# A change to a kernel

A Trainium2 kernel in raw Bass. Each change is traced through the code before it is run; then its result is given, and at the end why.

## The inputs

From the reference program:

~~~python
kernel_name = 'mk_adj_preln_d2_adj_r2_2c888b'
_drawn_inputs = setup_inputs
def setup_inputs(seed: int=0):
    np.random.seed(seed)
    _w = jnp.asarray
    def _rec_inputs():
        import jax
        import jax.numpy as jnp
        _gk = jax.random.key(seed)
        x = -0.001003 + 1 * jax.random.normal(jax.random.fold_in(_gk, 1), (6144, 128), jnp.float32)
        _a = jax.random.bernoulli(jax.random.fold_in(_gk, 2), 0.000325521, (6144, 6144))
        adj = _a.astype(jnp.int32)
        return (x, adj)
    x, adj = _rec_inputs()
    def _L0_gnn_setup():
        import jax, jax.numpy as jnp
        import numpy as np
        M = 6144
        N = 6144
        D = 128
        TEMPERATURE = 0.07
        NEG_PAD = jnp.float32(-2 ** 32 + 1)
        key = jax.random.key(seed)
        k1, k2, k3, k4 = jax.random.split(key, 4)
        xx_anchor = jax.random.normal(k1, (M, D), dtype=jnp.float32)
        inp = jax.random.normal(k2, (N, D), dtype=jnp.float32)
        adj = (jax.random.uniform(k3, (M, N)) < 0.002).astype(jnp.int32)
        limit = jnp.sqrt(6.0 / (D + D)).astype(jnp.float32)
        weight = jax.random.uniform(k4, (D, D), minval=-limit, maxval=limit, dtype=jnp.float32)
        return {'xx_anchor': xx_anchor, 'input': inp, 'adj': adj, 'weight': weight}
    _L0_gnn_all = _L0_gnn_setup()
    _L0_gnn_in = {k: v for k, v in _L0_gnn_all.items() if k in ('input', 'weight')}
    del _L0_gnn_all
    def _L1_gnn_setup():
        import jax, jax.numpy as jnp
        import numpy as np
        N = 4096
        IN = 128
        OUT = 128
        THR = 0.0001
        ALPHA = 0.2
        NEG = -1000000000.0
        key = jax.random.key(seed)
        k1, k2, k3, k4 = jax.random.split(key, 4)
        inp = jax.random.normal(k1, (N, IN), jnp.float32)
        W = jax.random.normal(k2, (IN, OUT), jnp.float32) * (1.414 * np.sqrt(2.0 / (IN + OUT)))
        a = jax.random.normal(k3, (2 * OUT, 1), jnp.float32) * (1.414 * np.sqrt(2.0 / (2 * OUT + 1)))
        adj = jax.random.randint(k4, (N, N), 0, 2, jnp.int32)
        return {'input': inp, 'W': W, 'a': a, 'adj': adj, 'M': N}
    _L1_gnn_all = _L1_gnn_setup()
    _L1_gnn_in = {k: v for k, v in _L1_gnn_all.items() if k in ('W', 'a')}
    del _L1_gnn_all
    return {'x': x, 'adj': adj, 'L0_gnn_input': _L0_gnn_in['input'], 'L0_gnn_weight': _L0_gnn_in['weight'], 'L1_gnn_W': _L1_gnn_in['W'], 'L1_gnn_a': _L1_gnn_in['a']}
def setup_inputs(seed=0):
    import zlib
    import numpy as np
    out = dict(_drawn_inputs(seed))
    spreads = {}
    factors = {}
    for name, (base, spread) in spreads.items():
        noise = np.random.default_rng([zlib.crc32(name.encode()), seed]).standard_normal(out[name].shape)
        drawn = base * np.exp(spread * noise) if base else spread * noise
        out[name] = jnp.asarray(drawn.astype(out[name].dtype))
    for name, factor in factors.items():
        out[name] = (out[name] * factor).astype(out[name].dtype)
    return out
~~~

## The kernel

This version passes the check below. Parts that the changes do not touch are left out, as marked.

~~~python
import concourse.bass as bass
from concourse import mybir
import itertools
from contextlib import ExitStack
F32 = mybir.dt.float32
BF16 = mybir.dt.bfloat16
I32 = mybir.dt.int32
U32 = mybir.dt.uint32
U8 = mybir.dt.uint8
F8 = mybir.dt.float8e4
ALU = mybir.AluOpType
ACT = mybir.ActivationFunctionType
# ... lines 13 to 22 left out
class Chain:
# ... lines 24 to 29 left out
    def step(self):
        self.n += 1
        self.eng.sem_inc(self.sem, 1)
        self.eng.wait_ge(self.sem, self.n)
    def reset(self):
        self.eng.sem_clear(self.sem)
        self.n = 0
# ... lines 37 to 44 left out
def dense_path(nc, x, adj, inp, w0, w1, a, out):
# ... lines 46 to 54 left out
    with ExitStack() as ctx:
# ... lines 56 to 159 left out
        def attention(layer):
# ... lines 161 to 170 left out
            with nc.Block() as block:
# ... lines 172 to 187 left out
                def _(dve):
                    link = Chain(dve, chain)
                    with dve.Fori(0, T) as t:
# ... lines 191 to 201 left out
                        for c in range(NC):
                            cs = slice(c * C, (c + 1) * C)
                            if layer == 0:
                                dve.wait_ge(score_r, t * NC + (c + 1))
                                link.step()
# ... lines 207 to 247 left out
                        link.reset()
# ... lines 249 to 311 left out
        with nc.Block() as block:
            @block.vector
            def _(dve):
                link = Chain(dve, chain)
                with dve.Fori(0, T) as t:
# ... lines 317 to 321 left out
                    link.reset()
# ... lines 323 to 358 left out
def fast_path(nc, x, adj, inp, w0, w1, a, out, overflow):
# ... lines 360 to 362 left out
    SIZES = [B] * (T // B)
    PART = 16
    INP_AT = [8, 12, 16]
    NB = len(SIZES)
    FROM = [sum(SIZES[:b]) for b in range(NB)]
# ... lines 368 to 397 left out
    def rows_of(tensor, b, start=0):
        t0, size = FROM[b] - start, SIZES[b]
        return tensor[t0 * P:(t0 + size) * P, :].rearrange("(p j) d -> p j d", j=size)
    def table_of(b):
        g = FROM[b] * P // THIRD
        return rows_of(tables[g], b, g * THIRD // P)
    def last_of(g):
        return max(b for b in range(NB) if FROM[b] * P < (g + 1) * THIRD)
    ctx = ExitStack()
    with ctx:
# ... lines 408 to 532 left out
        ws_kept, mean_kept, inp_summed, no_row_r, RT_r = (sem(s) for s in (
            "ws_kept", "mean_kept", "inp_summed", "no_row_r", "RT_r"))
# ... lines 535 to 538 left out
        spread_r, spread_used = sem("spread_r"), sem("spread_used")
# ... lines 540 to 542 left out
        hid_r, hid_turned, hid_kept, h_r, h_kept, rec_r = (sem(s) for s in (
            "hid_r", "hid_turned", "hid_kept", "h_r", "h_kept", "rec_r"))
# ... lines 545 to 553 left out
        def tiles(b):
            return bass.ds(FROM[b], SIZES[b])
        def edges(b):
            return bass.ds(FROM[b] * G, SIZES[b] * G)
        def wait(eng, s, value):
            if value > 0:
                eng.wait_ge(s, value)
# ... lines 561 to 592 left out
        RPARTS = [sum((SIZES[k] * G + 3) // 4 for k in range(b)) for b in range(NB + 1)]
        def parts_of(b):
            return RPARTS[b + 1] - RPARTS[b]
# ... lines 596 to 598 left out
        def halves(j):
            return [b for b in range(NB) if FROM[b] // B == j]
# ... lines 601 to 606 left out
        with nc.Block() as block:
            @block.sync
            def _(sp):
                def store(b):
                    sp.wait_ge(rec_r, b + 1)
                    sp.dma_start(table_of(b), hs[:, b % 2, 0:SIZES[b], :]).then_inc(table_stored[b % 2], 16)
                for n in range(NB):
                    for u in range(SIZES[n]):
                        for third in range(G):
                            load = (FROM[n] + u) * G + third
                            wait(sp, signed, load - RING + 1)
# ... lines 618 to 640 left out
                def own(j):
                    for b in halves(j):
                        at = FROM[b] - j * B
# ... lines 644 to 655 left out
            def _(pool):
# ... lines 657 to 700 left out
                link.reset()
                def neighbours(b, first, last):
                    pool.wait_ge(idx_r, b + 1)
                    if b < NB - 1:
                        wait(pool, att_r, b - 1)
                    for e in range(first, last):
                        at = FROM[b] * G + e
# ... lines 708 to 752 left out
                records(0, FROM[NB - 1], T)
# ... lines 754 to 756 left out
            def _(act):
                link = Chain(act, act_chain)
                act.wait_ge(key_const, 1)
                def convert(n, c):
                    load = FROM[n] * G + c
                    act.wait_ge(adj_loaded[load % RING], (load // RING + 1) * 16)
                    wait(act, folded, load - SIGNS + 1)
                    nc.scalar.activation(sign[:, load % SIGNS, :], ring[:, load % RING, :], ACT.Sign, bias=half_c[:],
                                         scale=1.0, saturate=False).then_inc(signed, 1)
                def hidden_x(b):
                    act.wait_ge(ln_x_r, (FROM[b] + SIZES[b] - 1) // PART + 1)
                    wait(act, hx_turned, b)
                    for t in range(SIZES[b]):
                        tile = FROM[b] + t
                        last = nc.scalar.activation(hx[:, t, :], x_all[:, tile, :], ACT.Relu,
                                                    bias=shift_x[:, tile:tile + 1], scale=rstd_x[:, tile:tile + 1])
                    last.then_inc(hx_r, 1)
                def keep_turned_x(b):
                    act.wait_ge(hx_turned, b + 1)
                    wait(act, g_made, b)
                    nc.scalar.copy(hx_t[:, 0:SIZES[b]], cols(W0, b)).then_inc(hx_kept, 1)
                def keep_high(b):
                    act.wait_ge(g_made, b + 1)
                    wait(act, spread_r, FROM[b])
                    nc.scalar.copy(g3[:, 0, 0:SIZES[b]], cols(W0, b)).then_inc(g_high, 1)
                def keep_R(b):
                    for i in range(0, SIZES[b] * G, 4):
                        width = min(4, SIZES[b] * G - i)
                        act.wait_ge(R_made, RPARTS[b] + i // 4 + 1)
                        nc.scalar.copy(R_all[:, bass.ds(FROM[b] * G + i, width), :],
                                       one_hot_bank(i // 4)[:, 0:width * P].rearrange("p (e r) -> p e r", r=P),
                                       saturate=False).then_inc(R_r, 1)
                def keep_RT(b):
                    for i in range(0, SIZES[b] * G, 4):
                        width = min(4, SIZES[b] * G - i)
                        act.wait_ge(RT_made, RPARTS[b] + i // 4 + 1)
                        nc.scalar.copy(RT_all[:, bass.ds(FROM[b] * G + i, width), :],
                                       one_hot_bank(parts_of(b) + i // 4)[:, 0:width * P].rearrange("p (e r) -> p e r", r=P),
                                       saturate=False).then_inc(RT_r, 1)
                def keep_h(b):
                    act.wait_ge(h_r, b + 1)
                    wait(act, table_stored[b % 2], 16 * (b // 2))
                    nc.scalar.copy(hs[:, b % 2, 0:SIZES[b], 0:D], cols(W1, b)).then_inc(h_kept, 1)
                def exponent(b):
                    act.wait_ge(centred, b + 1)
                    nc.scalar.activation(ex[:, 0:SIZES[b]], sc[:, 0:SIZES[b]], ACT.Exp, bias=zero_c[:],
                                         scale=1.0 / TEMPERATURE).then_inc(ex_r, 1)
                def exponent_of_edges(b):
                    act.wait_ge(d_r, b + 1)
                    nc.scalar.activation(x_e[:, 0:SIZES[b] * G], d_e[:, 0:SIZES[b] * G], ACT.Exp, bias=zero_c[:],
                                         scale=1.0 / TEMPERATURE).then_inc(exp_e_r, 1)
                def hidden(b):
                    act.wait_ge(ln_r, b + 1)
                    wait(act, hid_turned, b)
                    for t in range(SIZES[b]):
                        last = nc.scalar.activation(hid[:, t, :], x_all[:, FROM[b] + t, :], ACT.Relu,
                                                    bias=shift[:, t:t + 1], scale=rstd[:, t:t + 1])
                    last.then_inc(hid_r, 1)
                def keep_turned(b):
# ... lines 816 to 827 stand in the diff
                    if 0 <= b4 < NB:
                        hidden(b4)
                    more(2)
                    if 0 <= b3 < NB:
                        exponent_of_edges(b3)
                    if 0 <= b4 < NB:
                        keep_turned(b4)
                    more(1)
                    if 0 <= b1 < NB:
                        hidden_x(b1)
                    if 0 <= b4 < NB:
                        keep_h(b4)
                    if 0 <= b2 < NB:
                        keep_high(b2)
                    more(6)
                    if 0 <= b1 < NB:
                        keep_R(b1)
                    more(1)
                    if 0 <= b1 < NB:
                        keep_RT(b1)
                        keep_turned_x(b1)
                    more(1)
                    if n == 0:
                        act.wait_ge(wt_r, 1)
                        nc.scalar.copy(w1_t[:], W0[:, 0:P]).then_inc(wt_kept, 1)
                        act.wait_ge(ws_r, 1)
                        nc.scalar.copy(w1_s[:], W0[:, P:P + 3]).then_inc(ws_kept, 1)
                    if n == 1:
                        act.wait_ge(mean_r, 1)
                        nc.scalar.mul(mean_b[:], W1[:, 0:D], 1.0 / N).then_inc(mean_kept, 1)
                def elu_parts(j):
                    wait(act, out_r, j - 1)
                    act.wait_ge(att2_r, j + 1)
                    nc.scalar.activation(zr[j % 2], quads(att2[j % 4]), ACT.Relu, bias=zero_c[:], scale=-1.0).then_inc(neg_r, 1)
                    act.wait_ge(neg_r, j + 1)
                    nc.scalar.activation(zr[j % 2], zr[j % 2], ACT.Exp, bias=zero_c[:], scale=-1.0).then_inc(e_r, 1)
                def scale_last_edges(i):
                    act.wait_ge(w_act_r, i + 1)
                    wait(act, att2_r, 2 * i)
                    for e in range(BG - BY_ACT, BG):
                        last = nc.scalar.activation(RTp2[1][:, e, :], RT_all[:, (2 * i + 1) * BG + e, :], ACT.Copy,
                                                    scale=w_act[:, e - BG + BY_ACT:e - BG + BY_ACT + 1])
                    last.then_inc(scaled_r, 1)
                def exponent2(i):
                    act.wait_ge(cen2, i + 1)
                    nc.scalar.activation(ex2, sc2, ACT.Exp, bias=zero_c[:], scale=1.0).then_inc(ex2_r, 1)
                def exponent2_of_edges(i):
# ... lines 875 to 888 left out
            def _(dve):
# ... lines 890 to 898 left out
                def find(b, u):
                    tile = FROM[b] + u
# ... lines 901 to 905 left out
                def decode(b):
                    q, size = b % 2, SIZES[b]
                    w = size * NKEY
                    dve.wait_ge(keys_used, FROM[b] + size)
# ... lines 910 to 921 left out
                def list_columns(b):
# ... lines 923 to 939 left out
                def spread_lists(b):
                    q, size = b % 2, SIZES[b]
                    ts(pen_all[:, tiles(b), :], above[:, 0, 0:size], -1.0, FAR, ALU.add, ALU.mult)
                    tt(over_list[:, 0:size], over_list[:, 0:size], lists[:, 0:size, SLOTS - 1], ALU.max)
                    ts(empty_all[:, tiles(b)], cum[:, 0, 0:size], 0.0, None, ALU.is_equal)
                    per_third = lists[:, 0:size].unsqueeze(2).broadcast_to([P, size, G, SLOTS])
                    link(copy(lists3[:, q, 0:size, :, 0:SLOTS], per_third))
                    link(tt(lists3[:, q, 0:size, :, SLOTS:2 * SLOTS], per_third, lists3[:, q, 0:size, :, 0:SLOTS],
                            ALU.subtract))
                def ends_of_rows(b):
                    q, size = b % 2, SIZES[b]
                    n_e = size * G
                    dve.wait_ge(pref_r, b + 1)
                    tt(below[:, 0:n_e], iota_b[:].unsqueeze(1).broadcast_to([P, n_e, P]),
                       SA[:, BG:BG + n_e].unsqueeze(2).broadcast_to([P, n_e, P]), ALU.is_lt).then_inc(below_r, 1)
                    tt(lists3[:, q, 0:size, :, 2 * SLOTS].rearrange("p b g -> p g b"),
                       SA[:, 0:n_e].rearrange("p (b g) -> p g b", g=G), cum[:, 1:G + 1, 0:size], ALU.subtract)
                    tt(over_end[:, 0:n_e], over_end[:, 0:n_e], SA[:, BG:BG + n_e], ALU.max).then_inc(lists3_r, 1)
                def columns_of_edges(b):
# ... lines 959 to 976 left out
                def record(b):
# ... lines 978 to 989 left out
                    tt(pieces[:, :, 2 * D + 2], dst_w[:, 0:size], pieces[:, :, 2 * D + 1], ALU.subtract).then_inc(rec_r, 1)
                def score(b):
                    n_e = SIZES[b] * G
                    dve.wait_ge(X_r[b], n_e * 16)
                    for t in range(SIZES[b]):
                        dve.wait_ge(spread_r, FROM[b] + t + 1)
                        for e in range(t * G, (t + 1) * G):
                            g = e - t * G
                            prod = spread_bank(t)[:, g * P:(g + 1) * P]
                            last = stt(prod, prod, 1.0, x_of(b)[:, e, :], ALU.mult, ALU.mult,
                                       accum_out=s_e[:, b % 2, e:e + 1])
                        last.then_inc(spread_used, 1)
                def pieces_of_scores(b):
                    n_e = SIZES[b] * G
                    s, parts = s_e[:, b % 2, 0:n_e], s3[:, 0:n_e]
                    dve.wait_ge(spread_used, FROM[b] + SIZES[b])
                    link(copy(parts[:, :, 0], s))
                    link(tt(s_w[:, 0:n_e], s, parts[:, :, 0], ALU.subtract))
                    link(copy(parts[:, :, 1], s_w[:, 0:n_e]))
                    link(tt(parts[:, :, 2], s_w[:, 0:n_e], parts[:, :, 1], ALU.subtract))
                    tt(pick3[:, 0:n_e], ohs_all[:, edges(b), :].unsqueeze(2).broadcast_to([P, n_e, PIECES, SLOTS]),
                       parts.unsqueeze(3).broadcast_to([P, n_e, PIECES, SLOTS]), ALU.mult).then_inc(so_r, 1)
                def split_g(b):
                    size = SIZES[b]
                    dve.wait_ge(g_high, b + 1)
                    link(tt(g_r[:, 0:size], cols(W0, b), g3[:, 0, 0:size], ALU.subtract))
                    link(copy(g3[:, 1, 0:size], g_r[:, 0:size]))
                    tt(g3[:, 2, 0:size], g_r[:, 0:size], g3[:, 1, 0:size], ALU.subtract).then_inc(g3_r, 1)
                def centre(b):
                    size = SIZES[b]
                    score_, top = sc[:, 0:size], mi[:, 0:size, 0]
                    dve.wait_ge(rows_r, b + 1)
                    link(nc.vector.reduce_sum(score_, SB[:, 0:size * RW].rearrange("p (b c s) -> p b s c", b=size, c=PIECES), AX))
                    link(tt(score_, score_, pen_all[:, tiles(b), :], ALU.add))
                    link(nc.vector.reduce_max(top, score_, AX))
                    tt(score_, score_, mi[:, 0:size, 0:1].broadcast_to([P, size, SLOTS]), ALU.subtract).then_inc(centred, 1)
                def normalise(b):
                    size = SIZES[b]
                    parts = mi3[:, 0:size]
                    dve.wait_ge(ex_r, b + 1)
                    link(nc.vector.reduce_sum(sm[:, 0:size], ex[:, 0:size], AX))
                    link(nc.vector.reciprocal(mi[:, 0:size, 1], sm[:, 0:size]))
                    link(copy(parts[:, :, 0, :], mi[:, 0:size]))
                    link(tt(mi_w[:, 0:size], mi[:, 0:size], parts[:, :, 0, :], ALU.subtract))
                    link(copy(parts[:, :, 1, :], mi_w[:, 0:size]))
                    tt(parts[:, :, 2, :], mi_w[:, 0:size], parts[:, :, 1, :], ALU.subtract).then_inc(p_r, 1)
                def differences(b):
                    n_e = SIZES[b] * G
                    dve.wait_ge(pe_r, b + 1)
                    link(nc.vector.reduce_sum(
                        mie[:, 0:n_e], SB[:, B * RW:B * RW + n_e * 2 * PIECES].rearrange("p (e c k) -> p e k c", c=PIECES, k=2),
                        AX))
                    tt(d_e[:, 0:n_e], s_e[:, b % 2, 0:n_e], mie[:, 0:n_e, 0], ALU.subtract).then_inc(d_r, 1)
                def shares(b):
                    n_e = SIZES[b] * G
                    dve.wait_ge(exp_e_r, b + 1)
                    link(tt(p_e[:, 0:n_e], x_e[:, 0:n_e], mie[:, 0:n_e, 1], ALU.mult))
                    wait(dve, att_r, b)
                    tt(RTp[:, 0:n_e], RT_all[:, edges(b), :], p_e[:, 0:n_e].unsqueeze(2).broadcast_to([P, n_e, P]), ALU.mult
                       ).then_inc(RTp_r, 1)
                def rsqrt_of(rstd_, var_, half_, newton_):
                    link(ts(rstd_.bitcast(I32), var_.bitcast(I32), -0.5, RSQRT_SEED, ALU.mult, ALU.add))
                    for _ in range(3):
                        link(tt(newton_, rstd_, rstd_, ALU.mult))
                        link(tt(newton_, newton_, half_, ALU.mult))
                        link(stt(rstd_, newton_, 1.5, rstd_, ALU.add, ALU.mult))
                def norms_of_x(k):
                    part = bass.ds(k * PART, PART)
                    for t in range(PART):
                        last = nc.vector.bn_stats(stats[:, t, :], x_all[:, k * PART + t, :])
                    link(last)
                    for t in range(PART):
                        last = nc.vector.bn_aggr(mv_x[:, t, :], stats[:, t, :])
                    link(last)
                    ts(var_x[:], mv_x[:, :, 1], EPS, None, ALU.add)
                    link(ts(half_x[:], mv_x[:, :, 1], EPS, -0.5, ALU.add, ALU.mult))
                    rsqrt_of(rstd_x[:, part], var_x[:], half_x[:], newton_x[:])
                    stt(shift_x[:, part], mv_x[:, :, 0], -1.0, rstd_x[:, part], ALU.mult, ALU.mult).then_inc(ln_x_r, 1)
                def rows_without_edges(b):
                    wait(dve, att_r, b)
                    for t in range(SIZES[b]):
                        last = ts(no_row[:, t, :], ident[:], empty_all[:, FROM[b] + t:FROM[b] + t + 1], None, ALU.mult)
                    last.then_inc(no_row_r, 1)
                def add_attention(b):
                    dve.wait_ge(hx_r, b + 1)
                    dve.wait_ge(att_r, b + 1)
                    link(tt(x_all[:, tiles(b), :], x_all[:, tiles(b), :], cols(att_of(b), b), ALU.add))
                    for t in range(SIZES[b]):
                        last = nc.vector.bn_stats(stats[:, t, :], x_all[:, FROM[b] + t, :])
                    link(last)
                    for t in range(SIZES[b]):
                        last = nc.vector.bn_aggr(mv[:, t, :], stats[:, t, :])
                    link(last)
                def norms(b):
                    ts(var[:], mv[:, :, 1], EPS, None, ALU.add)
                    link(ts(half_var[:], mv[:, :, 1], EPS, -0.5, ALU.add, ALU.mult))
# ... lines 1086 to 1095 stand in the diff
                        shares(b3)
                    if 0 <= b1 < NB:
                        list_columns(b1)
                    if 0 <= b4 < NB:
                        record(b4)
                    if 0 <= b1 < NB:
                        spread_lists(b1)
                    if 0 <= b2 < NB:
                        split_g(b2)
                    if 0 <= b1 < NB:
                        ends_of_rows(b1)
                    if 0 <= b2 < NB:
                        score(b2)
                    if n < NB:
                        find(n, 0)
                    if 0 <= b2 < NB:
                        pieces_of_scores(b2)
                    if n < NB:
                        find(n, 1)
                    if n == 0:
                        dve.wait_ge(x_loaded, 48)
                        norms_of_x(0)
                    if 0 <= b1 < NB:
                        columns_of_edges(b1)
                    if 0 <= b3 < NB:
                        add_attention(b3)
                    if 0 <= b2 < NB:
                        centre(b2)
                    if 0 <= b3 < NB:
                        norms(b3)
                    if n < NB:
                        find(n, 2)
                    if n < 2:
                        norms_of_x(n + 1)
                    if 0 <= b2 < NB:
                        normalise(b2)
                    if n < NB:
                        find(n, 3)
                    if 0 <= b2 < NB:
                        rows_without_edges(b2)
                        differences(b2)
                    link.step()
                    link.reset()
                nc.vector.reduce_max(over[:, 0:1], over_rest[:], AX)
                nc.vector.reduce_max(over[:, 1:2], over_key[:], AX)
                nc.vector.reduce_max(over[:, 2:3], over_list[:], AX)
# ... lines 1142 to 1195 left out
                def weights2(i):
# ... lines 1197 to 1201 left out
                    wait(dve, scaled_r, i)
                    link(tt(w_act[:], w_e[:, own:], spread_shares(i)[:, own:, PK - 1], ALU.mult))
                    dve.sem_inc(w_act_r, 1)
                def shares2(j):
                    wait(dve, att2_r, j - 1)
                    w = shares_of(j // 2)[:, (j % 2) * BG:(j % 2 + 1) * BG]
                    n_e = BG if j % 2 == 0 else BG - BY_ACT
                    tt(RTp2[j % 2][:, 0:n_e], RT_all[:, bass.ds(j * BG, n_e), :],
                       w[:, 0:n_e].unsqueeze(2).broadcast_to([P, n_e, P]), ALU.mult).then_inc(RTp2_r, 1)
                def result(j):
                    dve.wait_ge(neg_r, j + 1)
                    link(stt(x_all[:, rows4(j), :], quads(att2[j % 4]), 0.0, x_all[:, rows4(j), :], ALU.max, ALU.add))
                    dve.wait_ge(e_r, j + 1)
                    stt(x_all[:, rows4(j), :], zr[j % 2], -1.0, x_all[:, rows4(j), :], ALU.add, ALU.add).then_inc(out_r, 1)
                pieces_of_own()
                for i in range(NQ + 2):
                    e1, e2 = 0 <= i - 1 < NQ, 0 <= i - 2
                    if i < NQ:
                        take(i)
                    if e1:
                        differences2(i - 1)
                    if e2:
                        result(2 * (i - 2))
                    if e1:
                        weights2(i - 1)
                        shares2(2 * (i - 1))
                    if i < NQ:
                        centre2(i)
                    if e1:
                        shares2(2 * (i - 1) + 1)
                    if i < NQ:
                        norm2(i)
                    if e2:
                        result(2 * (i - 2) + 1)
                link.step()
                link.reset()
            @block.tensor
            def _(pe):
                mm, tr = nc.tensor.matmul, nc.tensor.transpose
                pe.wait_ge(key_const, 1)
                def fold(n, c):
                    tile, third = FROM[n] + c // G, c % G
                    load = tile * G + third
                    if third == 0:
                        wait(pe, keys_used, tile - 1)
                    pe.wait_ge(signed, load + 1)
                    bank_ = K[tile % 2]
                    if third == 0:
                        mm(bank_[:], key_one[:], key_add[:], start=True, stop=False)
                    for j in range(TB):
                        last = mm(bank_[:], bits[:, third * TB + j, :], sign[:, load % SIGNS, j * FOLD:(j + 1) * FOLD],
                                  start=False, stop=(third == G - 1 and j == TB - 1))
                    last.then_inc(folded, 1)
# ... lines 1255 to 1261 stand in the diff
                            last = mm(spread_bank(t)[:, g * P:(g + 1) * P], R_all[:, (FROM[b] + t) * G + g, :],
                                      g3[:, c, t, :], start=(c == 0), stop=(c == PIECES - 1))
                    last.then_inc(spread_r, 1)
# ... lines 1265 to 1278 stand in the diff
                            pe.wait_ge(R_r, RPARTS[b] + i // 4 - 1)
                        mm(one_hot_bank(i // 4)[:, 0:width * P], step_of[:],
                           below[:, i:i + width].rearrange("p e r -> p (e r)"), start=True, stop=True).then_inc(R_made, 1)
                def make_RT(b):
                    n = parts_of(b)
                    for k in range(n):
                        width = min(4, SIZES[b] * G - 4 * k)
                        if n + k - 2 < n:
                            pe.wait_ge(R_r, RPARTS[b] + n + k - 1)
                        else:
                            pe.wait_ge(RT_r, RPARTS[b] + k - 1)
                        for e in range(4 * k, 4 * k + width):
                            last = mm(one_hot_bank(n + k)[:, (e - 4 * k) * P:(e - 4 * k + 1) * P], below[:, e, :], step_of[:],
                                      start=True, stop=True)
                        last.then_inc(RT_made, 1)
# ... lines 1294 to 1299 stand in the diff
                            last = mm(SA[:, e * LW:(e + 1) * LW], R_all[:, FROM[b] * G + e, :],
                                      lists3[:, b % 2, t, g, 0:LW], start=True, stop=True)
                    last.then_inc(lists_r, 1)
                def rows(b):
                    pe.wait_ge(so_r, b + 1)
                    pe.wait_ge(RT_r, RPARTS[b + 1])
                    for t in range(SIZES[b]):
                        for g in range(G):
                            e = t * G + g
                            last = mm(SB[:, t * RW:(t + 1) * RW], RT_all[:, FROM[b] * G + e, :],
                                      pick3[:, e].rearrange("p c s -> p (c s)"), start=(g == 0), stop=(g == G - 1))
                    last.then_inc(rows_r, 1)
                def edge_shares(b):
                    pe.wait_ge(p_r, b + 1)
                    for t in range(SIZES[b]):
                        for g in range(G):
                            e = t * G + g
                            at = B * RW + e * 2 * PIECES
                            last = mm(SB[:, at:at + 2 * PIECES], R_all[:, FROM[b] * G + e, :],
                                      mi3[:, t].rearrange("p c k -> p (c k)"), start=True, stop=True)
                    last.then_inc(pe_r, 1)
                def attend(b):
                    pe.wait_ge(no_row_r, b + 1)
                    pe.wait_ge(RTp_r, b + 1)
                    if att_of(b) is W1:
                        wait(pe, h_kept, b)
                    for t in range(SIZES[b]):
                        for g in range(G):
                            e = t * G + g
                            mm(att_of(b)[:, t * D:(t + 1) * D], RTp[:, e, :], x_of(b)[:, e, :],
                               start=(g == 0), stop=False)
                        last = mm(att_of(b)[:, t * D:(t + 1) * D], no_row[:, t, :], mean_b[:], start=False, stop=True)
                    last.then_inc(att_r, 1)
                def turn_hx(b):
                    pe.wait_ge(hx_r, b + 1)
                    wait(pe, g3_r, b)
                    wait(pe, spread_used, FROM[b])
                    for t in range(SIZES[b]):
                        last = tr(W0[:, t * P:(t + 1) * P], hx[:, t, :], ident[:])
                    last.then_inc(hx_turned, 1)
                def project_hx(b):
                    pe.wait_ge(hx_kept, b + 1)
                    for t in range(SIZES[b]):
                        last = mm(W0[:, t * D:(t + 1) * D], hx_t[:, t, :], w_sb[:, 0, :], start=True, stop=True)
                    last.then_inc(g_made, 1)
                def turn_hid(b):
                    pe.wait_ge(hid_r, b + 1)
                    wait(pe, h_kept, b)
                    for t in range(SIZES[b]):
                        last = tr(W1[:, t * P:(t + 1) * P], hid[:, t, :], ident[:])
                    last.then_inc(hid_turned, 1)
                def project_hid(b):
                    pe.wait_ge(hid_kept, b + 1)
                    pe.wait_ge(lists_kept, min(b + 3, NB))
                    wait(pe, rec_r, b)
                    for t in range(SIZES[b]):
# ... lines 1356 to 1367 stand in the diff
                    if 0 <= b2 < NB:
                        project_hx(b2)
                    if 0 <= b4 < NB:
                        turn_hid(b4)
                    more(1)
                    if 0 <= b4 < NB:
                        project_hid(b4)
                    more(2)
                    if 0 <= b3 < NB:
                        if b3 == 0:
                            pe.wait_ge(mean_kept, 1)
                        attend(b3)
                    if 0 <= b1 < NB:
                        first_edges(b1)
                    more(1)
                    if 0 <= b2 < NB:
                        spread(b2, 0)
                    more(1)
                    if 0 <= b2 < NB:
                        spread(b2, 1)
                        spread(b2, 2)
                        spread(b2, 3)
                    more(1)
                    if 0 <= b1 < NB:
                        make_R(b1)
                        turn_hx(b1)
                        edges_lists(b1)
                    if 0 <= b2 < NB:
                        rows(b2)
                    if 0 <= b1 < NB:
                        make_RT(b1)
                    more(5)
                    if n == 0:
                        pe.wait_ge(pool_const, 1)
                        pe.wait_ge(w_loaded, 48)
                        tr(W0[:, 0:P], w_sb[:, 1, :], ident[:]).then_inc(wt_r, 1)
                        pe.wait_ge(wt_kept, 1)
                        mm(W0[:, P:P + 3], w1_t[:], a_sb[:], start=True, stop=True).then_inc(ws_r, 1)
                        pe.wait_ge(ws_kept, 1)
                    if n == 1:
                        pe.wait_ge(inp_summed, 1)
                        mm(W1[:, 0:D], ones[:], inp_sum[:], start=True, stop=True).then_inc(mean_r, 1)
                pe.wait_ge(over_r, 1)
                mm(SB[0:1, 511:512], over1[:], ones[:, 0:1], start=True, stop=True).then_inc(over_sum, 1)
                def rows2(i):
                    pe.wait_ge(src_r, 1)
                    wait(pe, cen2, i - 1)
# ... lines 1415 to 1433 left out
                def attend2(j):
# ... lines 1435 to 1437 left out
                    wait(pe, out_r, j - 3)
# ... lines 1439 to 1476 left out
~~~

## The check

Each version is built for the chip and then run in the instruction-level simulator with its race detector on. The run must end, and the outputs must be finite and agree with the reference within bounds. A version can fail by a data race, a semaphore race, a deadlock, NaN or inf, wrong values, a read of memory that it has not written, or a refusal by the build. The simulator fills memory that was never written with NaN and refuses most reads of bytes that still belong to an earlier tile.

## Change 1, to the kernel above

~~~diff
--- before.py
+++ after.py
@@ -816,12 +816,26 @@
                     act.wait_ge(hid_turned, b + 1)
                     wait(act, h_r, b)
                     nc.scalar.copy(hid_t[:, 0:SIZES[b]], cols(W1, b)).then_inc(hid_kept, 1)
+                def drain(b2, b3, b4):
+                    if b4 < NB:
+                        hidden(b4)
+                        keep_turned(b4)
+                    if b2 < NB:
+                        keep_high(b2)
+                    if b4 < NB:
+                        keep_h(b4)
+                    if b3 < NB:
+                        exponent(b3)
+                        exponent_of_edges(b3)
                 for n in range(NB + 5):
                     b1, b2, b3, b4 = n - 1, n - 2, n - 3, n - 4
                     loads = iter(range(SIZES[n] * G if n < NB else 0))
                     def more(count):
                         for c in itertools.islice(loads, count):
                             convert(n, c)
+                    if n > NB:
+                        drain(b2, b3, b4)
+                        continue
                     if 0 <= b3 < NB:
                         exponent(b3)
                     more(1)
@@ -1086,10 +1100,39 @@
                     wait(dve, hid_r, b)
                     rsqrt_of(rstd[:], var[:], half_var[:], newton[:])
                     stt(shift[:], mv[:, :, 0], -1.0, rstd[:], ALU.mult, ALU.mult).then_inc(ln_r, 1)
+                def drain(b1, b2, b3, b4):
+                    if b1 < NB:
+                        decode(b1)
+                        list_columns(b1)
+                        spread_lists(b1)
+                        ends_of_rows(b1)
+                    if b3 < NB:
+                        shares(b3)
+                    if b4 < NB:
+                        record(b4)
+                    if b2 < NB:
+                        split_g(b2)
+                    if b1 < NB:
+                        columns_of_edges(b1)
+                    if b3 < NB:
+                        add_attention(b3)
+                        norms(b3)
+                    if b2 < NB:
+                        score(b2)
+                        pieces_of_scores(b2)
+                        rows_without_edges(b2)
+                        centre(b2)
+                        normalise(b2)
+                        differences(b2)
                 for n in range(NB + 5):
                     b1, b2, b3, b4 = n - 1, n - 2, n - 3, n - 4
                     if n == 1:
                         dve.wait_ge(pool_const, 1)
+                    if n >= NB:
+                        drain(b1, b2, b3, b4)
+                        link.step()
+                        link.reset()
+                        continue
                     if 0 <= b1 < NB:
                         decode(b1)
                     if 0 <= b3 < NB:
@@ -1255,7 +1298,7 @@
                 def spread(b, t):
                     pe.wait_ge(g3_r, b + 1)
                     pe.wait_ge(R_r, RPARTS[b + 1])
-                    pe.wait_ge(RT_r, RPARTS[b + 1])
+                    pe.wait_ge(RT_r, RPARTS[min(b + 2, NB)] if b >= NB - 2 else RPARTS[b + 1])
                     wait(pe, spread_used, FROM[b] + t // 3)
                     for g in range(G):
                         for c in range(PIECES):
@@ -1265,14 +1308,14 @@
                 def first_edges(b):
                     pe.wait_ge(deg_r, b + 1)
                     wait(pe, lists_kept, b)
-                    wait(pe, rec_r, b - 2)
+                    wait(pe, rec_r, b - 3 if b == NB - 1 else b - 2)
                     n_e = SIZES[b] * G
                     rhs = deg[:, 0:SIZES[b]].rearrange("p b g -> p (b g)")
                     mm(SA[:, 0:n_e], tri_lt[:], rhs, start=True, stop=True)
                     mm(SA[:, BG:BG + n_e], tri_le[:], rhs, start=True, stop=True).then_inc(pref_r, 1)
                 def make_R(b):
                     pe.wait_ge(below_r, b + 1)
-                    wait(pe, spread_used, FROM[b])
+                    wait(pe, spread_used, FROM[NB - 2] if b == NB - 1 else FROM[b])
                     for i in range(0, SIZES[b] * G, 4):
                         width = min(4, SIZES[b] * G - i)
                         if i // 4 >= 2:
@@ -1294,6 +1337,7 @@
                 def edges_lists(b):
                     pe.wait_ge(R_r, RPARTS[b + 1])
                     pe.wait_ge(lists3_r, b + 1)
+                    wait(pe, rec_r, b - 2)
                     for t in range(SIZES[b]):
                         for g in range(G):
                             e = t * G + g
@@ -1356,12 +1400,39 @@
                         mm(W1[:, t * D:(t + 1) * D], hid_t[:, t, :], w_sb[:, 1, :], start=True, stop=True)
                         last = mm(small_of(b)[:, 3 * t:3 * t + 3], hid_t[:, t, :], w1_s[:], start=True, stop=True)
                     last.then_inc(h_r, 1)
+                def drain(b1, b2, b3, b4):
+                    if b2 < NB:
+                        project_hx(b2)
+                    if b1 < NB:
+                        edge_shares(b3)
+                    if b4 < NB:
+                        turn_hid(b4)
+                        project_hid(b4)
+                    if NB <= b1 and b3 < NB:
+                        edge_shares(b3)
+                    if b1 < NB:
+                        first_edges(b1)
+                        make_R(b1)
+                        edges_lists(b1)
+                        make_RT(b1)
+                    if b3 < NB:
+                        attend(b3)
+                    if b2 < NB:
+                        for t in range(SIZES[b2]):
+                            spread(b2, t)
+                    if b1 < NB:
+                        turn_hx(b1)
+                    if b2 < NB:
+                        rows(b2)
                 for n in range(NB + 5):
                     b1, b2, b3, b4 = n - 1, n - 2, n - 3, n - 4
                     loads = iter(range(SIZES[n] * G if n < NB else 0))
                     def more(count):
                         for c in itertools.islice(loads, count):
                             fold(n, c)
+                    if n >= NB:
+                        drain(b1, b2, b3, b4)
+                        continue
                     if 0 <= b3 < NB:
                         edge_shares(b3)
                     more(1)
~~~

### Trace

1. Hunks in order.
 - ACT: `drain(b2, b3, b4)` replaces the trip body for `n > NB`: hidden, keep_turned, keep_high, keep_h, exponent, exponent_of_edges.
 - DVE: `drain(b1, b2, b3, b4)` for `n >= NB`, with `link.step(); link.reset()` kept.
 - PE `spread`: the RT_r target rises for `b >= NB - 2`.
 - PE `first_edges`: the rec_r target falls by one for the last block.
 - PE `make_R`: the spread_used target falls to FROM[NB-2] for the last block.
 - PE `edges_lists`: gains `wait(pe, rec_r, b - 2)`.
 - PE: `drain` for `n >= NB`, which moves first_edges, make_R, edges_lists and make_RT ahead of attend and spread.

2. Numbers. N = 6144 and P = 128 give T = 48 tiles. The four finds per trip, and the printed spreads 0 to 3, give B = 4 and NB = 12. G = 3, so each block has 12 edges columns and three parts; RPARTS[b] = 3b, with RPARTS[12] = 36 as the last entry. For `spread`, b = 10 and b = 11 both index RPARTS[12], in range. Earlier trips keep the old order: FROM[b], b-2 and RPARTS[b+1] all stay for b < 10. The new `edges_lists` wait is already implied there by first_edges. Trips 0 to 11 therefore do not change.

3. Does n = 12 deadlock, with ACT still on the old body?
 - PE: project_hx(10), edge_shares(9), turn_hid(8), project_hid(8), first_edges(11), make_R(11), edges_lists(11), make_RT(11), attend(9), spread(10), turn_hx(11), rows(10).
 - ACT: exponent(9), hidden(8), exponent_of_edges(9), keep_turned(8), hidden_x(11), keep_h(8), keep_high(10), keep_R(11), keep_RT(11), keep_turned_x(11).
 - DVE: decode(11) through ends_of_rows(11), shares(9), record(8), split_g(10), columns_of_edges(11), add_attention(9), norms(9), score(10), pieces, rows_without_edges, centre, normalise, differences(10).

 project_hx(10) needs hx_kept 11, from ACT trip 11. exponent(9) lets DVE finish normalise(9), edge_shares(9) feeds differences(9), and d_r 10 frees exponent_of_edges(9). turn_hid(8) needs hid_r 9 from hidden(8). project_hid(8) needs lists_kept 11 and rec_r 8, both from trip 11. first_edges(11) needs rec_r 8, met by record(7). ends_of_rows(11) follows, so below_r is 12.

 make_R(11) needs spread_used 40, met by score(9). edges_lists(11) needs R_r 36 and rec_r 9. record(8) lies after shares(9), which needs exp_e_r 10 and att_r 9, both available without edges_lists. The printed waits lead on. Some of record's and columns_of_edges' lines are left out.

 make_RT(11) exchanges with keep_RT(11): targets R_r 35, 36, then RT_r 34. attend(9) needs RTp_r 10 and no_row_r 10, and h_kept 9 if on W1; all are earlier. spread(10) needs g3_r 11 from split_g(10) and RT_r 36. turn_hx(11) needs spread_used 44, so score(10), which follows add_attention(9) and attend(9). rows(10) needs so_r 11. No cycle.

4. DVE ends trip 12 waiting on trip 13 of the others: normalise(10) needs ex_r 11. ACT trip 13 runs hidden(9), with ln_r 10 from norms(9), then keep_turned(9), keep_high(11), keep_h(9), exponent(10). PE trip 13 is project_hx(11), turn_hid(9), project_hid(9), which need hx_kept 12, hid_r 10, hid_kept 10, lists_kept 12 and rec_r 9. columns_of_edges(11) comes before normalise(10), so these are met. exponent(10) runs, p_r becomes 11, edge_shares(10) gives differences(10), and exponent_of_edges(10) gives shares(10). Putting edge_shares after project_hid here is necessary because ACT has keep_h before exponent; the order agrees.

5. Trips 13 to 16. PE goes on with attend(10), spread(11), rows(11). DVE does shares(10), record(9), split_g(11), add_attention(10), norms(10), score(11). At 14, hidden(10) needs ln_r 11, project_hid(10) needs rec_r 10, keep_h(10) needs table_stored[0] 80, which is five stores. exponent(11) then edge_shares(11) follow the same chain. At 15 block 11 is projected and recorded. Trip 16 has b4 = 12 and does nothing but the DVE reset. Every block is run once.

6. Does make_R(11) overwrite one-hot banks that keep_RT(10) still reads? Formerly spread(10)'s RT_r wait stood before it; now no RT_r wait does. project_hx(10), earlier on PE, waits hx_kept 11, raised by keep_turned_x(10), which ACT issues after keep_RT(10). The Trainium skill says ScalarE is strict FIFO and an engine-attached increment fires at completion; `last.then_inc(hx_r, 1)` over four activations uses that too. The wait on hx_kept orders the two.

7. Do spread and one-hot parts meet in a bank? score(9) is finished by spread_used 40 before make_R(11). spread(10) waits for all 36 RT copies, so ACT has left the banks before scores land there. spread(11) finds spread_used 44. turn_hx(11) retains its spread_used and g3_r waits on W0.

8. SA: first_edges(11) may now run before record(8) reads small_of(8). The skill's bank rule forbids overlap in time: DVE reaches record(8) only after ends_of_rows(11), which waited pref_r 12, so the write has ended, and edges_lists(11) waits rec_r 9. make_R writes elsewhere by name. `start=True` clears bits, not data. Whether small_of lies in columns 0 to 23 of SA is left out. If it did, record(8) would read prefixes; the printed lines do not show that.

9. Gather for block 11: columns_of_edges(11) now precedes attend(9) and score(10), so idx_r 12 no longer implies that attend(9) has read its X. `if b < NB - 1` drops the att_r wait for b = 11. If x_of(11) shared the slot of block 9, the gather would race. x_of is left out; the exemption and the call form `x_of(b)` fit a buffer of its own. This stays open, not shown as a fault.

10. Reused SBUF. g3 slot 0: keep_high(11) waits spread_r 44. RTp: shares(10) waits att_r 10. no_row: att_r 10 or 11. mi3: normalise(10) follows differences(9), so edge_shares(9) has read. below: ends_of_rows(11) follows pref_r 12, issued after make_RT(10) in PE order. shift and rstd: norms waits hid_r. W1: turn_hid(9) needs hid_r 10, after add_attention(9). SB: rows(10) needs so_r 11, after differences(9).

11. add_attention ends with unlinked bn_aggr and norms reads mv next. The skill warns that DRAIN alone does not order this. In the earlier text at n = 14 (b3 = 11, b2 = 12) centre is skipped, so the identical pair on the same bytes was already adjacent and ran clean; the drain repeats that pair at n = 12 and 13. Residual risk is small.

12. Weighing: waits are satisfiable in every trip, and the lowered targets are offset by the moved or raised ones. The riskiest access is first_edges(11) writing SA before record(8), closed in time by `dve.wait_ge(pref_r, b + 1)` and the new `wait(pe, rec_r, b - 2)`; the unseen x_of is the remaining doubt. The forecast is a pass.

Verdict before the run: it passes the check (chance of passing: 75 in 100).

### Result

The version passed the check. It also gave the right result on a Trainium2 chip.

## Why change 1 passed

A near version deadlocked:

~~~text
DeadlockException: Deadlock detected!
simulate(): machine quiescent with 8 timeline(s) still parked — deadlock:
  Core 0: DVE waits for PE, PE waits for ACT, ACT waits for DVE.
  The program has branches, so an instruction said to be still to come may never run.
  Core 0: DVE is stuck at I-4804 (TensorReduce, kernel.py:1053): pe_r (Sem155) is 9 and must be >= 10. PE I-8136 (Matmult, kernel.py:1362) would add 1, but comes 20 instructions after I-8115, where PE is stuck; 2 more instructions would add to it.
[cut]
~~~

From that version to this one:

~~~diff
--- before.py
+++ after.py
@@ -1404,8 +1404,10 @@
                     if b2 < NB:
                         project_hx(b2)
+                    if b1 < NB:
+                        edge_shares(b3)
                     if b4 < NB:
                         turn_hid(b4)
                         project_hid(b4)
-                    if b3 < NB:
+                    if NB <= b1 and b3 < NB:
                         edge_shares(b3)
                     if b1 < NB:
~~~

The easiest place to break was the first drained PE trip, n = 12, where ACT still runs its old body because its test is `n > NB`. There ACT issues `exponent_of_edges(9)` before `keep_turned(8)`, and that waits d_r 10 from `differences(9)`, the end of DVE's trip 11. `differences(9)` waits pe_r 10, which only `edge_shares(9)` gives. So PE must issue `edge_shares(9)` before `project_hid(8)`, whose `pe.wait_ge(hid_kept, b + 1)` needs `keep_turned(8)`. The lines `if b1 < NB:` / `edge_shares(b3)` ensure it.

The near version put `edge_shares` after `project_hid` in every drained trip. Its message shows pe_r at 9 with 10 needed, DVE in a TensorReduce, and the cycle DVE to PE to ACT to DVE. PE's stop is likely the hid_kept wait: the 20 instructions fit eight matmuls of `project_hid(8)` plus twelve of `edge_shares(9)`.

From n = 13 ACT runs `keep_h` before `exponent`, so `edge_shares(10)` must follow `project_hid(9)`; the guard `NB <= b1 and b3 < NB` gives that. The reverse order there was not run. The rule, from the code: in-order engines must take a shared chain of waits in compatible orders.

The trace in hindsight. The forecast was right. Step 3 decided it: it lists `edge_shares(9)` before `turn_hid(8)` on PE and carries d_r 10 to `exponent_of_edges(9)`; it does not name the opposite order as a deadlock. Step 4 gives the reason for the other order from n = 13. Step 11 is false in its premise: the printed `add_attention` ends with `link(last)` after the `bn_aggr` loop, so `norms` does not read mv behind an unlinked write and that risk does not exist. Step 1 is false for b = 11: its `RT_r` target in `spread` is RPARTS[12] before and after, so it rises only for b = 10. Neither changes the forecast. Recounted: RPARTS[12] = 36, spread_used 40 for `make_R(11)`, R_r 35 and 36 then RT_r 34, table_stored[0] 80.

Steps 8 and 9 rested on left-out lines (`small_of`, `x_of`), and step 3 partly on those of `record` and `columns_of_edges`. The pass shows no fault in those accesses on this run. Step 12 ranked the SA write as riskiest; the near version's fault was the place of `edge_shares`.

To carry over. When a drain reorders the stages of in-order engines and the engines switch to it on different trips, walk the mixed trip separately: for each wait, check that its producer is not issued behind an instruction that waits, through another engine, on the waiter.
